# A change to a kernel

A Trainium2 kernel in raw Bass. Each change is traced through the code before it is run; then its result is given, and at the end why.

## The inputs

From the reference program:

~~~python
kernel_name = 'mk_cond_resid_d2_seqx_r4_5b225a'
~~~

The reference program's inputs, by name, type and shape:

~~~text
x: float32 [2, 1024, 256]
cond_1024: float32 [2, 256]
L0_cond_base_layer: float32 [256, 256]
L0_cond_w1: float32 [256, 256]
L0_cond_b1: float32 [256]
L0_cond_w2: float32 [256, 4096]
L0_cond_b2: float32 [4096]
L0_cond_ln_g: float32 [256]
L0_cond_ln_b: float32 [256]
L1_cond_Wx: float32 [256, 256]
L1_cond_Wh: float32 [256, 256]
L1_cond_b: float32 [256]
~~~

## The kernel

This version passes the check below. Parts that the changes do not touch are left out, as marked.

~~~python
from contextlib import ExitStack
import numpy as np
import concourse.bass as bass
from concourse import mybir
F32, F16 = mybir.dt.float32, mybir.dt.float16
ACT, ALU = mybir.ActivationFunctionType, mybir.AluOpType
P = 128
NB = 2
T = 1024
D = 256
NM = D // P
RANK = 8
COLS = NM * NB
BLOCK = 32
HALF = BLOCK // 2
NBLOCK = T // BLOCK
SCALE = 256.0
LN_EPS = 1e-5
A, B = 0, 1
def cond_recurrence(nc, x, cond, base, w1, b1, w2, b2, ln_g, ln_b, wx, wh, b, out):
    ctx = ExitStack()
    with ctx:
        def sb(name, shape, dt=F32):
            return ctx.enter_context(nc.sbuf_tensor(name, shape, dt))
        def pb(name, shape, dt=F32):
            return ctx.enter_context(nc.psum_tensor(name, shape, dt))
        def sem(name):
            return ctx.enter_context(nc.semaphore(name))
        ident = sb("ident", [P, P])
        ident16 = sb("ident16", [P, P], F16)
        wh_f = sb("wh_f", [P, NM, D])
        wx_f = sb("wx_f", [P, NM, D])
# ... lines 33 to 35 left out
        wh_s = sb("wh_s", [P, 2, NM, D], F16)
        wx_s = sb("wx_s", [P, 2, NM, D], F16)
        base_s = sb("base_s", [P, 2, NM, D], F16)
        lay_s = sb("lay_s", [P, 2, NB, NM, D], F16)
# ... lines 40 to 45 left out
        cond_n = sb("cond_n", [NB, D])
        cond_c = sb("cond_c", [P, COLS])
        stats = sb("stats", [NB, 6])
        mv = sb("mv", [NB, 2])
        veps = sb("veps", [NB, 1])
        rstd = sb("rstd", [NB, 2])
        warm = sb("warm", [NB, 1])
        vec_r = sb("vec_r", [3 * NM, P])
        vec_c = sb("vec_c", [P, 3, NM])
        ae = sb("ae", [P, NM, NB])
# ... lines 56 to 63 stand in the diff
        xa_s = sb("xa_s", [NB * 4 * RANK, 2, NB, BLOCK], F16)
        x_in = sb("x_in", [P, P])
        x_f = sb("x_f", [P, BLOCK, NM, NB])
        x_s = sb("x_s", [P, 2, NM, NB, BLOCK], F16)
        y_new = sb("y_new", [P, BLOCK, NM, NB])
        y_cur = sb("y_cur", [P, BLOCK, NM, NB])
        y_s = sb("y_s", [P, 2, BLOCK, NM, NB], F16)
        h_f = sb("h_f", [P, BLOCK, COLS])
        h_pre = sb("h_pre", [P, 2, NM, NB], F16)
        h_rnd = sb("h_rnd", [P, 2, NM, NB], F16)
        h_lo = sb("h_lo", [P, 2, NM, NB], F16)
        o_sum = sb("o_sum", [P, HALF * COLS])
        o_row = sb("o_row", [HALF * COLS, P])
        acc = [pb(f"acc{par}", [P, 512]) for par in range(2)]
        pre = [pb(f"pre{half}", [P, NM, 512]) for half in range(2)]
        p_w = pb("p_w", [P, 512])
        p_f = pb("p_f", [P, 512])
        s_cond, s_vec, s_w1, s_b2, s_base = sem("s_cond"), sem("s_vec"), sem("s_w1"), sem("s_b2"), sem("s_base")
        s_w2 = [sem(f"s_w2_{n}") for n in range(4 * NM)]
        s_wh, s_wx, s_b, s_bw = sem("s_wh"), sem("s_wx"), sem("s_b"), sem("s_bw")
        s_ident = sem("s_ident")
        s_ones = sem("s_ones")
        s_hi = sem("s_hi")
        s_split = sem("s_split")
# ... lines 88 to 96 left out
        s_hid = sem("s_hid")
        s_hidhi = sem("s_hidhi")
        s_w2hi = sem("s_w2hi")
        s_w2lo = sem("s_w2lo")
        s_abcol = sem("s_abcol")
        s_abst = sem("s_abst")
        s_abt = sem("s_abt")
        s_abts = sem("s_abts")
        s_lmm = sem("s_lmm")
        s_basehi = sem("s_basehi")
        s_baselo = sem("s_baselo")
        s_xa = sem("s_xa")
        s_xahi = sem("s_xahi")
        s_xas = sem("s_xas")
        s_layhi = sem("s_layhi")
        s_layer = sem("s_layer")
        s_link = sem("s_link")
        s_sum = [sem("s_sumA"), sem("s_sumB")]
        s_presum = [sem("s_presumA"), sem("s_presumB")]
        s_hpre = [sem("s_hpreA"), sem("s_hpreB")]
        s_hrnd = [sem("s_hrndA"), sem("s_hrndB")]
        s_hf = [sem("s_hfA"), sem("s_hfB")]
# ... lines 119 to 124 stand in the diff
        s_xturn = sem("s_xturn")
        s_xsplit = sem("s_xsplit")
        s_ymm = sem("s_ymm")
        s_ysplit = sem("s_ysplit")
        s_osum = sem("s_osum")
        s_oturn = sem("s_oturn")
        s_orow = sem("s_orow")
        s_store = sem("s_store")
        s_ofree = sem("s_ofree")
        s_own = sem("s_own")
        W2_PIECES = [(q, k) for q in range(4) for k in range(NM)]
        def tile_of_ab(q):
            return slice(q * P * RANK, (q + 1) * P * RANK)
        x_rows = x.rearrange("b t (m p) -> t m b p", p=P)
        out_rows = out.rearrange("b t (m p) -> t m b p", p=P)
        cols = lambda ap: ap.rearrange("p t m b -> p (t m b)")
        def take(eng, s, n):
            eng.wait_ge(s, n)
            eng.sem_clear(s)
        PARTS = [(0, 0), (1, 0), (0, 1), (1, 1)]
        LAYER = [(bb, mo, ki, pw, px) for bb in range(NB) for mo in range(NM) for ki in range(NM) for pw, px in PARTS]
        PRODUCTS = [(mo, None, 0, 0) for mo in range(NM)] + [(mo, ki, pw, py) for mo in range(NM) for ki in range(NM)
# ... lines 147 to 152 stand in the diff
            return slice(at, at + COLS)
        block = ctx.enter_context(nc.Block())
        @block.sync
        def _(sync):
            def load_w2(n):
                q, k = W2_PIECES[n]
# ... lines 159 to 171 stand in the diff
            sync.wait_ge(s_xfree, 1)
            sync.dma_start(x_in[:, :], x_rows[BLOCK:2 * BLOCK]).then_inc(s_xload, 16)
            sync.sem_inc(s_ofree, 1)
            def store(q, t0, more=True):
                sync.wait_ge(s_orow, q + 1)
                sync.dma_start(out_rows[t0], o_row[:, :]).then_inc(s_store, 16)
                sync.wait_ge(s_store, (q + 1) * 16)
                if more:
                    sync.sem_inc(s_ofree, 1)
            with sync.Fori(0, NBLOCK - 2) as i:
                sync.wait_ge(s_xfree, i + 2)
                sync.dma_start(x_in[:, :], x_rows[bass.ds((i + 2) * BLOCK, BLOCK)]).then_inc(s_xload, 16)
                for half in range(2):
                    store(i * 2 + half, bass.ds(i * BLOCK + half * HALF, HALF))
            for q in range(2 * (NBLOCK - 2), 2 * NBLOCK):
                store(q, slice(q * HALF, (q + 1) * HALF), more=q < 2 * NBLOCK - 1)
        @block.gpsimd
        def _(pool):
            nc.gpsimd.memset(ident[:, :], 0.0).then_inc(s_ident, 1)
# ... lines 191 to 203 stand in the diff
            pool.wait_ge(s_b, 16)
            step(1, nc.gpsimd.tensor_scalar(b_row[:, :], b_row[:, :], SCALE, None, ALU.mult))
            step(2, nc.gpsimd.tensor_copy(b_parts[:, 0, :], b_row[:, :]))
            step(3, nc.gpsimd.tensor_sub(b_rest[:, :], b_row[:, :], b_parts[:, 0, :]))
            step(4, nc.gpsimd.tensor_copy(b_parts[:, 1, :], b_rest[:, :]))
            step(5, nc.gpsimd.tensor_sub(b_parts[:, 2, :], b_rest[:, :], b_parts[:, 1, :]))
            pool.wait_ge(s_ones, 2)
            pool.dma_start(b_w[0:3, :], b_parts[0:1, :, :]).then_inc(s_bw, 16)
# ... lines 212 to 221 stand in the diff
                for bb, mo, ki, pw, px in todo:
                    last = nc.tensor.matmul(py[:, mo, bb, :], lay_s[:, pw, bb, ki, mo * P:(mo + 1) * P],
                                            x_s[:, px, ki, bb, :], start=(bb, mo, ki, pw, px) == LAYER[0],
                                            stop=True, skip_group_check=True)
                return last
            def input_products(half, todo):
                t = slice(half * HALF, (half + 1) * HALF)
                for mo, ki, pw, py in todo:
                    dst = pre[half][:, mo, 0:HALF * NB]
                    out_channels = slice(mo * P, (mo + 1) * P)
                    if ki is None:
                        last = nc.tensor.matmul(dst, b_w[:, out_channels], ones[:, :], start=True, stop=True,
                                                skip_group_check=True)
                    else:
                        last = nc.tensor.matmul(dst, wx_s[:, pw, ki, out_channels], y_s[:, py, t, ki, :],
                                                start=False, stop=True, skip_group_check=True)
# ... lines 238 to 243 stand in the diff
            def chain_step(half, u, last=False):
                par = u % 2
                full = acc[par][:, z_cols(half, u)].rearrange("p (m b) -> p m b", b=NB)
                def onto(dst, pw, mo, ki, h):
                    return nc.tensor.matmul(dst, wh_s[:, pw, ki, mo * P:(mo + 1) * P], h[:, par, ki, :],
                                            start=False, stop=True, skip_group_check=True)
                for ki in range(NM):
                    pe.wait_ge(s_hpre[half], NM * u + ki + 1)
                    for mo in range(NM):
                        for pw in range(2):
                            onto(full[:, mo, :], pw, mo, ki, h_pre)
                if not last:
                    pe.wait_ge(s_hrnd[half], u + 1)
                    for mo in range(NM):
                        for ki in range(NM):
                            done = onto(pre[half][:, mo, u * NB:(u + 1) * NB], 0, mo, ki, h_rnd)
                        done.then_inc(s_presum[half], 1)
                pe.wait_ge(s_hlo[half], u + 1)
                for mo, ki in TILES:
# ... lines 263 to 272 stand in the diff
                    if 0 <= fill < 3 and not (last and half == B):
                        if fill == 0 and half == B:
# ... lines 275 to 280 stand in the diff
                    if u == 6 and not first:
                        clear_states(1 - half)
                    if u == 7 and not first:
                        pe.sem_clear(s_hlo[1 - half])
# ... lines 285 to 290 stand in the diff
                            product = layer_products(share(LAYER, 7, u - LAYERS - 1))
                        if u == LAYERS + 5:
                            product.then_inc(s_ymm, 1)
            pe.wait_ge(s_ident, 4)
            pe.wait_ge(s_cond, 16)
            for k in range(NM):
                nc.tensor.transpose(p_w[:, k * NB:(k + 1) * NB], cond_r[:, k * P:(k + 1) * P], ident[0:NB, 0:NB])
            pe.wait_ge(s_vec, 48)
            nc.tensor.transpose(p_w[:, 64:64 + 3 * NM], vec_r[:, :], ident[0:3 * NM, 0:3 * NM]).then_inc(s_turn0, 1)
            pe.wait_ge(s_norm, 1)
            for k in range(NM):
                last = nc.tensor.transpose(acc[0][:, k * NB:(k + 1) * NB], cond_n[:, k * P:(k + 1) * P],
                                           ident[0:NB, 0:NB])
            last.then_inc(s_turn0, 1)
            pe.wait_ge(s_ae, 1)
            pe.wait_ge(s_w1, 16)
            for mo in range(NM):
                for k in range(NM):
# ... lines 309 to 315 stand in the diff
                for pw, ready in ((0, s_w2hi), (1, s_w2lo)):
                    pe.wait_ge(ready, n + 1)
                    for r in range(RANK):
                        c = 64 + (q * RANK + r) * 2 * NB
# ... lines 320 to 326 stand in the diff
                    q = 2 * side + k
                    done = nc.tensor.matmul(pre[A][0:NB * 4 * RANK, bank, k * P:(k + 1) * P],
                                            ab_st[:, q].rearrange("p b s r -> p (b s r)"), ident16[:, :],
# ... lines 330 to 337 stand in the diff
                    for pw, px in PARTS:
# ... lines 339 to 362 stand in the diff
                                               xa_s[:, px, :, :].rearrange("p b t -> p (b t)"),
                                               start=False, stop=True, skip_group_check=True)
            product.then_inc(s_ymm, 1)
            for par in range(2):
                nc.tensor.matmul(acc[par][:, 0:HALF * COLS], ident16[:, :], ident16[:, 0:HALF * COLS], start=True,
                                 stop=True, skip_group_check=True)
            pe.wait_ge(s_abts, 2)
            for bb in range(NB):
# ... lines 371 to 386 stand in the diff
                half_steps(A)
# ... lines 388 to 394 stand in the diff
                nc.scalar.activation(h_pre[:, n % 2, m, :], src, func, scale=scale).then_inc(s_hpre[(n // HALF) % 2], 1)
            def give_h(n, src, func, scale, rounded=True, final=False):
                half = (n // HALF) % 2
                if not final:
                    nc.scalar.activation(p_f[:, 0:COLS], src, func, scale=scale).then_inc(s_hf[half], 1)
                if rounded:
# ... lines 401 to 420 stand in the diff
            def w2_high(n):
                q, k = W2_PIECES[n]
                act.wait_ge(s_w2[n], 16)
                nc.scalar.copy(w2_s[:, 0, k, tile_of_ab(q)], w2_f[:, k, tile_of_ab(q)]).then_inc(s_w2hi, 1)
            for n in range(3):
# ... lines 426 to 428 left out
            for m in range(NM):
                for dst in (hid_s[:, m, 0, :], hid[:, m, :]):
                    last = nc.scalar.activation(dst, p_w[:, 256 + m * NB:256 + (m + 1) * NB], ACT.Gelu, bias=vec_c[:, 2, m:m + 1])
            last.then_inc(s_hidhi, 1)
            def high(dst, src, s):
                act.wait_ge(s, 16)
                nc.scalar.activation(dst[:, 0].rearrange("p k n -> p (k n)"),
                                     src[:, :, :].rearrange("p k n -> p (k n)"), ACT.Copy,
# ... lines 437 to 458 stand in the diff
                half_block(A)
            half_block(B)
            half_block(A)
            half_block(B, last=True)
        @block.vector
        def _(dve):
            px = p_w[:, 0:P].rearrange("p (t m b) -> p m b t", m=NM, b=NB)
            def keep_x():
                take(dve, s_xturn, 1)
                nc.vector.tensor_copy(cols(x_f[:, :, :, :]), p_w[:, 0:P]).then_inc(s_xfree, 1)
            def split_x_high():
                nc.vector.tensor_copy(x_s[:, 0], px).then_inc(s_own, 1)
            def split_x_low():
                dve.wait_ge(s_own, 1)
                nc.vector.tensor_sub(x_s[:, 1], px, x_s[:, 0]).then_inc(s_xsplit, 1)
            def finish_y():
                take(dve, s_ymm, 1)
                py = p_w[:, P:2 * P].rearrange("p (m b t) -> p t m b", m=NM, b=NB)
                nc.vector.scalar_tensor_tensor(y_new[:, :, :, :], x_f[:, :, :, :], 2.0, py,
                                               ALU.mult, ALU.add).then_inc(s_own, 1)
            def split_y_high():
                dve.wait_ge(s_own, 2)
                nc.vector.tensor_copy(cols(y_s[:, 0]), cols(y_new[:, :, :, :])).then_inc(s_own, 1)
            def split_y_low():
                take(dve, s_own, 3)
                nc.vector.tensor_sub(cols(y_s[:, 1]), cols(y_new[:, :, :, :]), cols(y_s[:, 0])).then_inc(s_ysplit, 1)
            def keep_y():
                nc.vector.tensor_copy(cols(y_cur[:, :, :, :]), cols(y_new[:, :, :, :])).then_inc(s_own, 1)
                take(dve, s_own, 1)
            def sum_out(half):
# ... lines 489 to 497 stand in the diff
                at = half * (HALF // 2) * COLS
                full = acc[par][:, at:at + (HALF // 2) * COLS].rearrange("p (t m b) -> p t m b", m=NM, b=NB)
                nc.vector.tensor_copy(full, early).then_inc(s_seed[par], 1)
            def chain_step(half, u):
                par = u % 2
                dve.wait_ge(s_hf[half], u + 1)
# ... lines 504 to 517 stand in the diff
                            sum_out(1 - half)
                        if u == 1:
                            dve.sem_clear(s_hf[1 - half])
                            dve.sem_clear(s_hkeep[1 - half])
                        if u == 2 and half == A:
                            keep_y()
                        if u == 3:
                            row_out()
                    if SEED - 1 <= u < SEED + 1 and not (last and half == B):
                        if u == SEED - 1:
                            take(dve, s_fill, 1)
                        dve.wait_ge(s_hkeep[half], u + 1)
                        seed(1 - half, (u - 1) % 2)
                    if half == B and not last and u == 0:
                        split_y_low()
                    if half == B or last:
                        continue
                    if u == 6:
                        keep_x()
                    if u == 7:
                        split_x_high()
                    if u == LAYERS:
                        split_x_low()
                    if u == LAYERS + 6:
# ... lines 542 to 552 stand in the diff
            linked(nc.vector.tensor_scalar(veps[:, :], mv[:, 1:2], LN_EPS, None, ALU.add))
            dve.sem_inc(s_var, 1)
            dve.wait_ge(s_sqrt, 1)
            linked(nc.vector.reciprocal(rstd[:, 0:1], rstd[:, 1:2]))
            linked(nc.vector.tensor_scalar(rstd[:, 1:2], rstd[:, 0:1], rstd[:, 0:1], veps[:, 0:1], ALU.mult, ALU.mult))
            linked(nc.vector.tensor_scalar(rstd[:, 1:2], rstd[:, 1:2], -0.5, 1.5, ALU.mult, ALU.add))
            linked(nc.vector.tensor_mul(rstd[:, 0:1], rstd[:, 0:1], rstd[:, 1:2]))
            nc.vector.tensor_scalar(cond_n[:, :], cond_r[:, :], mv[:, 0:1], rstd[:, 0:1],
                                    ALU.subtract, ALU.mult).then_inc(s_norm, 1)
            dve.wait_ge(s_turn0, 1)
            nc.vector.tensor_copy(cond_c[:, :], p_w[:, 0:COLS]).then_inc(s_condc, 1)
            nc.vector.tensor_copy(vec_c[:, :, :].rearrange("p v m -> p (v m)"),
                                  p_w[:, 64:64 + 3 * NM]).then_inc(s_vecc, 1)
            dve.wait_ge(s_vecc, 1)
            dve.wait_ge(s_turn0, 2)
            for k in range(NM):
                last = nc.vector.tensor_scalar(ae[:, k, :], acc[0][:, k * NB:(k + 1) * NB], vec_c[:, 0, k:k + 1],
                                               vec_c[:, 1, k:k + 1], ALU.mult, ALU.add)
            last.then_inc(s_ae, 1)
            def w2_low(n):
                q, k = W2_PIECES[n]
                dve.wait_ge(s_w2hi, n + 1)
                nc.vector.tensor_sub(w2_s[:, 1, k, tile_of_ab(q)], w2_f[:, k, tile_of_ab(q)],
# ... lines 576 to 606 stand in the diff
                st = ab_st[:, q].rearrange("p q b s r -> p (q b) s r")
# ... lines 608 to 633 stand in the diff
                half_steps(A)
            half_steps(B)
            half_steps(A, last=True)
# ... lines 637 to 643 stand in the diff
    from concourse.bass_utils import run_bass_kernel_spmd
    ins = dict(x=x, cond=cond_1024, base=L0_cond_base_layer, w1=L0_cond_w1, b1=L0_cond_b1, w2=L0_cond_w2,
               b2=L0_cond_b2, ln_g=L0_cond_ln_g, ln_b=L0_cond_ln_b, wx=L1_cond_Wx, wh=L1_cond_Wh, b=L1_cond_b)
    nc = bacc.Bacc("TRN2", target_bir_lowering=False, num_devices=1)
    arrays, args = {}, {}
# ... lines 649 to 656 left out
~~~

## The check

Each version is built for the chip and then run in the instruction-level simulator with its race detector on. The run must end, and the outputs must be finite and agree with the reference within bounds. A version can fail by a data race, a semaphore race, a deadlock, NaN or inf, wrong values, a read of memory that it has not written, or a refusal by the build. The simulator fills memory that was never written with NaN and refuses most reads of bytes that still belong to an earlier tile. The race detector takes semaphore waits and drains, with what follows from them, as order. Queue order serves between TensorE's matmuls and transposes, except in the row-tile case below; on another engine it does not order a compute instruction's write after an earlier compute instruction's read, whatever the distance. It also counts as data races, when nothing orders them, two engines on one PSUM bank and 32-partition quadrant, reads included; two matmuls from different row tiles of one tiling mode into one bank and quadrant; and two Pool instructions in which different Q7 cores both read or both write the same 16 partitions, the cores being counted from each operand's start partition. A wait on an engine's compute instruction covers its earlier compute instructions. Most reads of SBUF or PSUM bytes last written under another tensor's name are refused, padding included.

## Change 1, to the kernel above

~~~diff
--- before.py
+++ after.py
@@ -56,8 +56,7 @@
         hid = sb("hid", [P, NM, NB])
         hid_s = sb("hid_s", [P, NM, 2, NB], F16)
         w2_s = sb("w2_s", [P, 2, NM, 2 * D * RANK], F16)
-        ab_sum = sb("ab_sum", [P, 4, RANK, NB])
-        b2_c = sb("b2_c", [P, 4, RANK])
+        b2_q = sb("b2_q", [4, P * RANK])
         ab_f = sb("ab_f", [P, 4, NB, RANK])
         ab_st = sb("ab_st", [P, 4, NB, 4, RANK], F16)
         ab_t = sb("ab_t", [NB * 4 * RANK, 4, P], F16)
@@ -119,6 +118,9 @@
         s_hlo = [sem("s_hloA"), sem("s_hloB")]
         s_hkeep = [sem("s_hkeepA"), sem("s_hkeepB")]
         s_fill = sem("s_fill")
+        s_b2turn, s_b2seed = sem("s_b2turn"), sem("s_b2seed")
+        s_xhi0, s_yhi0, s_ylo0, s_yrest = sem("s_xhi0"), sem("s_yhi0"), sem("s_ylo0"), sem("s_yrest")
+        s_laysum = sem("s_laysum")
         s_seed = [sem("s_seed0"), sem("s_seed1")]
         s_xload = sem("s_xload")
         s_xfree = sem("s_xfree")
@@ -147,6 +149,7 @@
                                                              for pw, py in PARTS]
         INPUT = sorted(PRODUCTS, key=lambda product: product[0])
         TILES = [(mo, ki) for mo in range(NM) for ki in range(NM)]
+        BASE = [(bb, c, pw) for bb in range(NB) for c in range(2 * NM) for pw in range(2)]
         FILL, FIRST_FILL, LAYERS, SEED = 2, 6, 8, 10
         def z_cols(half, u):
             at = (half * (HALF // 2) + u // 2) * COLS
@@ -159,13 +162,11 @@
                 sync.dma_start(w2_f[:, k, tile_of_ab(q)], w2[k * P:(k + 1) * P, tile_of_ab(q)]).then_inc(s_w2[n], 16)
             sync.dma_start(cond_r[:, :], cond).then_inc(s_cond, 16)
             load_w2(0)
-            for n, v in enumerate((ln_g, ln_b, b1)):
-                sync.dma_start(vec_r[n * NM:(n + 1) * NM, :], v.rearrange("(m p) -> m p", p=P)).then_inc(s_vec, 16)
             sync.dma_start(w1_f[:, :, :], w1.rearrange("(k p) n -> p k n", p=P)).then_inc(s_w1, 16)
-            load_w2(1)
-            sync.dma_start(x_in[:, :], x_rows[0:BLOCK]).then_inc(s_xload, 16)
-            for n in range(2, len(W2_PIECES)):
+            for n in range(1, len(W2_PIECES)):
                 load_w2(n)
+                if n == 3:
+                    sync.dma_start(x_in[:, :], x_rows[0:BLOCK]).then_inc(s_xload, 16)
             sync.dma_start(base_f[:, :, :], base.rearrange("(k p) n -> p k n", p=P)).then_inc(s_base, 16)
             sync.dma_start(wh_f[:, :, :], wh.rearrange("(k p) n -> p k n", p=P)).then_inc(s_wh, 16)
             sync.dma_start(wx_f[:, :, :], wx.rearrange("(k p) n -> p k n", p=P)).then_inc(s_wx, 16)
@@ -191,13 +192,13 @@
             nc.gpsimd.memset(ident16[:, :], 0.0).then_inc(s_ident, 1)
             nc.gpsimd.memset(ones[:, :], 1.0).then_inc(s_ones, 1)
             nc.gpsimd.memset(b_w[:, :], 0.0).then_inc(s_ones, 1)
-            nc.gpsimd.memset(xa_s[:, :, :, :], 0.0).then_inc(s_ones, 1)
+            nc.gpsimd.memset(ab_st[:, :, :, :, :], 0.0).then_inc(s_ones, 1)
             pool.wait_ge(s_ident, 2)
             for e in (ident, ident16):
                 nc.gpsimd.affine_select(out=e[:, :], in_=e[:, :], compare_op=ALU.not_equal, fill=1.0,
                                         base=0, pattern=[[-1, P]], channel_multiplier=1).then_inc(s_ident, 1)
             pool.dma_start(b_row[:, :], b.rearrange("(a n) -> a n", a=1)).then_inc(s_b, 16)
-            pool.dma_start(b2_c[:, :, :], b2.rearrange("(q p r) -> p q r", q=4, r=RANK)).then_inc(s_b2, 16)
+            pool.dma_start(b2_q[:, :], b2.rearrange("(q n) -> q n", q=4)).then_inc(s_b2, 16)
             def step(n, ins):
                 ins.then_inc(s_bparts, 1)
                 pool.wait_ge(s_bparts, n)
@@ -212,10 +213,12 @@
         @block.tensor
         def _(pe):
             def turn_x():
-                take(pe, s_xload, 16)
+                pe.wait_ge(s_xload, 16)
                 nc.tensor.transpose(p_w[:, 0:P], x_in[:, :], ident[:, :]).then_inc(s_xturn, 1)
-            def turn_out():
-                take(pe, s_osum, 1)
+            def turn_out(last=False):
+                pe.wait_ge(s_osum, 1)
+                if not last:
+                    pe.sem_clear(s_osum)
                 nc.tensor.transpose(p_w[0:HALF * COLS, 0:P], o_sum[:, :], ident[:, :]).then_inc(s_oturn, 1)
             def layer_products(todo):
                 py = p_w[:, P:2 * P].rearrange("p (m b t) -> p m b t", m=NM, b=NB)
@@ -238,6 +241,18 @@
                 return last
             def share(todo, n, k):
                 return todo[k * n:(k + 1) * n]
+            def base_products(todo):
+                for bb, c, pw in todo:
+                    cols_c = slice(c * P, (c + 1) * P)
+                    last = nc.tensor.matmul(pre[B][:, bb, cols_c], ident16[:, :],
+                                            base_s[:, pw].rearrange("p k n -> p (k n)")[:, cols_c],
+                                            start=(bb, c, pw) == BASE[0], stop=True, skip_group_check=True)
+                return last
+            def state_products(todo, h):
+                for pw, mo, ki in todo:
+                    last = nc.tensor.matmul(pre[A][:, mo, 0:NB], wh_s[:, pw, ki, mo * P:(mo + 1) * P], h[:, 0, ki, :],
+                                            start=False, stop=True, skip_group_check=True)
+                return last
             def clear_states(half):
                 pe.sem_clear(s_hpre[half])
                 pe.sem_clear(s_hrnd[half])
@@ -263,10 +278,17 @@
                     done = onto(full[:, mo, :], 0, mo, ki, h_lo)
                 done.then_inc(s_sum[half], 1)
             def half_steps(half, first=False, last=False):
-                for u in range(HALF):
-                    if u >= SEED and u < SEED + 2 and not (last and half == B):
-                        take(pe, s_seed[u % 2], 1)
+                for u in range(1 if first else 0, HALF):
+                    seeded = (SEED <= u < SEED + 2 and not (last and half == B)) or (first and u < 3)
+                    if seeded:
+                        pe.wait_ge(s_seed[u % 2], 1)
                     chain_step(half, u, last=last and half == B and u == HALF - 1)
+                    if seeded:
+                        pe.sem_clear(s_seed[u % 2])
+                    if first and u < 5:
+                        summed = base_products(share(BASE, 2, u + 3))
+                        if u % 2 == 0:
+                            summed.then_inc(s_laysum, 1)
                     if u == 1 and not first:
                         turn_out()
                     fill = u - (FIRST_FILL if first else FILL)
@@ -275,6 +297,7 @@
                             take(pe, s_ysplit, 1)
                         if first and fill == 0:
                             pe.wait_ge(s_layer, 2 * NB)
+                            pe.wait_ge(s_yrest, 1)
                         filled = input_products(1 - half, share(INPUT, 6, fill))
                         if fill == 2:
                             filled.then_inc(s_fill, 1)
@@ -285,6 +308,8 @@
                     if half == A and not last:
                         if u == 5:
                             turn_x()
+                        if u == 7:
+                            pe.sem_clear(s_xload)
                         if u == LAYERS + 1:
                             take(pe, s_xsplit, 1)
                         if LAYERS < u <= LAYERS + 5:
@@ -309,7 +334,15 @@
                     last = nc.tensor.matmul(p_w[:, 256 + mo * NB:256 + (mo + 1) * NB], w1_f[:, k, mo * P:(mo + 1) * P],
                                             ae[:, k, :], start=k == 0, stop=k == NM - 1)
             last.then_inc(s_hmm, 1)
+            pe.wait_ge(s_b2, 16)
+            for r in range(RANK):
+                nc.tensor.transpose(acc[1][:, 64 + 4 * r:64 + 4 * (r + 1)],
+                                    b2_q[:, :].rearrange("q (p r) -> q r p", r=RANK)[:, r, :], ident[0:4, 0:4])
+            pe.wait_ge(s_ones, 3)
+            nc.tensor.matmul(acc[0][:, 64:64 + P], ident16[:, :], ab_st[:, 0:2].rearrange("p q b s r -> p (q b s r)"),
+                             start=True, stop=True, skip_group_check=True).then_inc(s_b2turn, 1)
             pe.wait_ge(s_hid, 1)
+            pe.wait_ge(s_b2seed, 1)
             for n, (q, k) in enumerate(W2_PIECES):
                 if n == 2:
                     turn_x()
@@ -320,7 +353,7 @@
                         w = w2_s[:, pw, k, tile_of_ab(q)].rearrange("p (d r) -> p r d", r=RANK)
                         last = nc.tensor.matmul(acc[0][:, c:c + 2 * NB], w[:, r, :],
                                                 hid_s[:, k].rearrange("p s b -> p (s b)"),
-                                                start=n == 0 and pw == 0 and r == 0, stop=True, skip_group_check=True)
+                                                start=False, stop=True, skip_group_check=True)
             last.then_inc(s_abcol, 1)
             def turn_ab(side, bank):
                 for k in range(NM):
@@ -330,8 +363,7 @@
                                             start=k == 0, stop=True, skip_group_check=True)
                 done.then_inc(s_abt, 1)
             py = p_w[:, P:2 * P].rearrange("p (m c) -> p m c", m=NM)
-            take(pe, s_xsplit, 1)
-            pe.wait_ge(s_basehi, 1)
+            pe.wait_ge(s_xsplit, 1)
             pe.wait_ge(s_baselo, 1)
             for mo in range(NM):
                 for ki in range(NM):
@@ -339,24 +371,23 @@
                         nc.tensor.matmul(py[:, mo, :], base_s[:, pw, ki, mo * P:(mo + 1) * P],
                                          x_s[:, px, ki, :, :].rearrange("p b t -> p (b t)"),
                                          start=mo + ki + pw + px == 0, stop=True, skip_group_check=True)
-            for bb in range(NB):
-                for pw in range(2):
-                    nc.tensor.matmul(pre[B][:, bb, :], ident16[:, :], base_s[:, pw].rearrange("p k n -> p (k n)"),
-                                     start=pw == 0, stop=True, skip_group_check=True)
             pe.wait_ge(s_abst, 1)
             turn_ab(1, 0)
             pe.wait_ge(s_abst, 2)
-            for ki in range(NM):
-                for px in range(2):
-                    xa = nc.tensor.matmul(acc[1][0:NB * 4 * RANK, 0:NB * BLOCK],
-                                          ab_st[:, ki].rearrange("p b s r -> p (b s r)"),
-                                          x_s[:, px, ki, :, :].rearrange("p b t -> p (b t)"),
-                                          start=ki + px == 0, stop=True, skip_group_check=True)
+            for bb in range(NB):
+                rows = slice(bb * 4 * RANK, (bb + 1) * 4 * RANK)
+                for ki in range(NM):
+                    for px in range(2):
+                        xa = nc.tensor.matmul(acc[1][rows, bb * BLOCK:(bb + 1) * BLOCK],
+                                              ab_st[:, ki, bb].rearrange("p s r -> p (s r)"), x_s[:, px, ki, bb, :],
+                                              start=ki + px == 0, stop=True, skip_group_check=True)
             xa.then_inc(s_xa, 1)
             turn_ab(0, 1)
+            base_products(share(BASE, 4, 0))
+            pe.sem_clear(s_xsplit)
+            pe.sem_clear(s_xload)
             pe.wait_ge(s_abts, 1)
-            pe.wait_ge(s_xas, NB)
-            pe.wait_ge(s_ones, 3)
+            pe.wait_ge(s_xas, 1)
             for mo in range(NM):
                 for px in range(2):
                     product = nc.tensor.matmul(py[:, mo, :], ab_t[:, 2 + mo, :],
@@ -371,16 +402,26 @@
                 rows = slice(bb * 4 * RANK, (bb + 1) * 4 * RANK)
                 for k in range(NM):
                     layer = nc.tensor.matmul(pre[B][:, bb, k * D:(k + 1) * D], ab_t[rows, k, :],
-                                             ab_t[rows, 2:4, :].rearrange("p k d -> p (k d)"), start=False, stop=True,
-                                             skip_group_check=True)
+                                             ab_t[rows, 2:4, :].rearrange("p k d -> p (k d)"), start=bb == 1 and k == 0,
+                                             stop=True, skip_group_check=True)
                 layer.then_inc(s_lmm, 1)
-            take(pe, s_ysplit, 1)
-            pe.wait_ge(s_split, 1)
             pe.wait_ge(s_bw, 16)
-            input_products(A, INPUT).then_inc(s_fill, 1)
-            for par in range(2):
-                take(pe, s_seed[par], 1)
-            pe.wait_ge(s_split, 2)
+            input_products(A, [product for product in INPUT if product[1] is None])
+            pe.wait_ge(s_hi, 2)
+            pe.wait_ge(s_hpre[A], NM)
+            state_products([(0, mo, ki) for mo, ki in TILES], h_pre)
+            pe.wait_ge(s_hlo[A], 1)
+            state_products([(0, mo, ki) for mo, ki in TILES], h_lo)
+            pe.wait_ge(s_split, 3)
+            state_products([(1, mo, 0) for mo in range(NM)], h_pre)
+            pe.wait_ge(s_yhi0, 1)
+            input_products(A, [product for product in INPUT if product[1] is not None and product[3] == 0])
+            pe.wait_ge(s_ylo0, 1)
+            input_products(A, [product for product in INPUT if product[1] is not None and product[3] == 1])
+            pe.wait_ge(s_split, 4)
+            for mo in range(NM):
+                state_products([(1, mo, 1)], h_pre).then_inc(s_presum[A], 1)
+            base_products(share(BASE, 4, 1)).then_inc(s_laysum, 1)
             half_steps(A, first=True)
             for _ in range(NBLOCK - 2):
                 half_steps(B)
@@ -388,7 +429,7 @@
             half_steps(B)
             half_steps(A, last=True)
             half_steps(B, last=True)
-            turn_out()
+            turn_out(last=True)
         @block.scalar
         def _(act):
             def give_pre(n, m, src, func, scale):
@@ -401,20 +442,42 @@
                     nc.scalar.activation(h_rnd[:, n % 2].rearrange("p m b -> p (m b)"), src, func,
                                          scale=scale).then_inc(s_hrnd[half], 1)
                 nc.scalar.activation(h_f[:, (n - 1) % BLOCK, :], src, func, scale=scale).then_inc(s_hkeep[half], 1)
+            def layer_high(bb, k, ready, n):
+                act.wait_ge(ready, n)
+                nc.scalar.copy(lay_s[:, 0, bb, k, :], pre[B][:, bb, k * D:(k + 1) * D]).then_inc(s_layhi, 1)
+            def first_step():
+                for m in range(NM):
+                    act.wait_ge(s_presum[A], m + 1)
+                    give_pre(1, m, pre[A][:, m, 0:NB], ACT.Tanh, 1.0 / SCALE)
+                src = pre[A][:, :, 0:NB]
+                nc.scalar.activation(p_f[:, 0:COLS].rearrange("p (m b) -> p m b", b=NB), src, ACT.Tanh,
+                                     scale=1.0 / SCALE).then_inc(s_hf[A], 1)
+                nc.scalar.activation(h_rnd[:, 1], src, ACT.Tanh, scale=1.0 / SCALE).then_inc(s_hrnd[A], 1)
+                nc.scalar.activation(h_f[:, 0, :].rearrange("p (m b) -> p m b", b=NB), src, ACT.Tanh,
+                                     scale=1.0 / SCALE).then_inc(s_hkeep[A], 1)
             def half_block(half, first=False, last=False):
-                for u in range(HALF):
+                for u in range(1 if first else 0, HALF):
                     final = last and u == HALF - 1
                     n = half * HALF + u + 1
                     if not final:
                         for m in range(NM):
                             act.wait_ge(s_presum[half], NM * u + m + 1)
                             give_pre(n, m, pre[half][:, m, u * NB:(u + 1) * NB], ACT.Tanh, 1.0 / SCALE)
-                    act.wait_ge(s_sum[half], u + 1)
+                    act.wait_ge(s_sum[half], u if first else u + 1)
                     give_h(n, acc[u % 2][:, z_cols(half, u)], ACT.Tanh, 1.0 / SCALE,
                            rounded=not (last and u >= HALF - 2), final=final)
                     if u == 1 and not first:
                         act.sem_clear(s_presum[1 - half])
                         act.sem_clear(s_sum[1 - half])
+                    if first and u in (1, 3, 5):
+                        bb, k = divmod((u + 1) // 2, NM)
+                        layer_high(bb, k, s_laysum, (u + 1) // 2)
+                    if first and u == 6:
+                        act.wait_ge(s_yrest, 1)
+                        nc.scalar.copy(y_cur[:, :, :, :].rearrange("p t m b -> p (t m b)"),
+                                       y_new[:, :, :, :].rearrange("p t m b -> p (t m b)"))
+            for n, v in enumerate((ln_g, ln_b, b1)):
+                act.dma_start(vec_r[n * NM:(n + 1) * NM, :], v.rearrange("(m p) -> m p", p=P)).then_inc(s_vec, 16)
             act.wait_ge(s_var, 1)
             nc.scalar.activation(rstd[:, 1:2], veps[:, :], ACT.Sqrt).then_inc(s_sqrt, 1)
             nc.scalar.activation(warm[:, :], veps[:, :], ACT.Gelu)
@@ -437,22 +500,25 @@
                                      scale=SCALE).then_inc(s_hi, 1)
             for n in range(3, len(W2_PIECES)):
                 w2_high(n)
+                if n == 5:
+                    act.wait_ge(s_xturn, 1)
+                    nc.scalar.copy(cols(x_f[:, :, :, :]), p_w[:, 0:P]).then_inc(s_xfree, 1)
+                    nc.scalar.copy(x_s[:, 0], p_w[:, 0:P].rearrange("p (t m b) -> p m b t", m=NM, b=NB)).then_inc(s_xhi0, 1)
             act.wait_ge(s_base, 16)
             nc.scalar.copy(base_s[:, 0].rearrange("p k n -> p (k n)"),
                            base_f[:, :, :].rearrange("p k n -> p (k n)")).then_inc(s_basehi, 1)
-            high(wx_s, wx_f, s_wx)
-            high(wh_s, wh_f, s_wh)
             act.wait_ge(s_condc, 1)
             for m in range(NM):
                 give_pre(0, m, cond_c[:, m * NB:(m + 1) * NB], ACT.Copy, 1.0)
             give_h(0, cond_c[:, :], ACT.Copy, 1.0)
+            high(wx_s, wx_f, s_wx)
+            high(wh_s, wh_f, s_wh)
             for n, side in enumerate((1, 0)):
                 act.wait_ge(s_abt, n + 1)
                 nc.scalar.copy(ab_t[:, 2 * side:2 * side + 2, :].rearrange("p q d -> p (q d)"),
                                pre[A][0:NB * 4 * RANK, n, 0:NM * P]).then_inc(s_abts, 1)
-            for bb in range(NB):
-                act.wait_ge(s_lmm, bb + 1)
-                nc.scalar.copy(lay_s[:, 0, bb].rearrange("p k n -> p (k n)"), pre[B][:, bb, :]).then_inc(s_layhi, 1)
+            layer_high(0, 0, s_lmm, 1)
+            first_step()
             half_block(A, first=True)
             for _ in range(NBLOCK - 2):
                 half_block(B)
@@ -489,9 +555,12 @@
                 steps = slice(half * HALF, (half + 1) * HALF)
                 nc.vector.tensor_add(o_sum[:, :], cols(y_cur[:, steps]),
                                      h_f[:, steps, :].rearrange("p t c -> p (t c)")).then_inc(s_osum, 1)
-            def row_out():
-                take(dve, s_oturn, 1)
-                take(dve, s_ofree, 1)
+            def row_out(last=False):
+                dve.wait_ge(s_oturn, 1)
+                dve.wait_ge(s_ofree, 1)
+                if not last:
+                    dve.sem_clear(s_oturn)
+                    dve.sem_clear(s_ofree)
                 nc.vector.tensor_copy(o_row[:, :], p_w[0:HALF * COLS, 0:P]).then_inc(s_orow, 1)
             def seed(half, par):
                 early = pre[half][:, :, 0:HALF * NB].rearrange("p m (t q b) -> p t q m b", q=2, b=NB)[:, :, par]
@@ -504,14 +573,18 @@
                 nc.vector.tensor_sub(h_lo[:, par].rearrange("p m b -> p (m b)"), p_f[:, 0:COLS],
                                      h_pre[:, par].rearrange("p m b -> p (m b)")).then_inc(s_hlo[half], 1)
             def layer_low(bb, k):
-                dve.wait_ge(s_layhi, bb + 1)
+                dve.wait_ge(s_layhi, bb * NM + k + 1)
                 nc.vector.tensor_sub(lay_s[:, 1, bb, k, :], pre[B][:, bb, k * D:(k + 1) * D],
                                      lay_s[:, 0, bb, k, :]).then_inc(s_layer, 1)
             def half_steps(half, first=False, last=False):
-                for u in range(HALF):
+                for u in range(1 if first else 0, HALF):
                     chain_step(half, u)
-                    if first and u < 2 * NB:
-                        layer_low(u // NM, u % NM)
+                    if first and u == 1:
+                        y_high0(B)
+                        dve.wait_ge(s_yhi0, 2)
+                        y_low0(B, s_yrest)
+                    if first and 2 <= u < 2 + 2 * NB:
+                        layer_low((u - 2) // NM, (u - 2) % NM)
                     if not first:
                         if u == 0:
                             dve.wait_ge(s_hkeep[half], 1)
@@ -542,11 +615,22 @@
                         finish_y()
                     if u == LAYERS + 7:
                         split_y_high()
+            def y_new0(half):
+                t = slice(half * HALF, (half + 1) * HALF)
+                py = p_w[:, P:2 * P].rearrange("p (m b t) -> p t m b", m=NM, b=NB)
+                return nc.vector.scalar_tensor_tensor(y_new[:, t], x_f[:, t], 2.0, py[:, t], ALU.mult, ALU.add)
+            def y_high0(half):
+                t = slice(half * HALF, (half + 1) * HALF)
+                nc.vector.tensor_copy(cols(y_s[:, 0, t]), cols(y_new[:, t])).then_inc(s_yhi0, 1)
+            def y_low0(half, done):
+                t = slice(half * HALF, (half + 1) * HALF)
+                nc.vector.tensor_sub(cols(y_s[:, 1, t]), cols(y_new[:, t]), cols(y_s[:, 0, t])).then_inc(done, 1)
             count = [0]
             def linked(ins):
                 count[0] += 1
                 ins.then_inc(s_link, 1)
                 dve.wait_ge(s_link, count[0])
+            nc.vector.memset(acc[1][0:NB * 4 * RANK, 0:NB * BLOCK], 0.0)
             dve.wait_ge(s_cond, 16)
             linked(nc.vector.bn_stats(stats[:, :], cond_r[:, :]))
             linked(nc.vector.bn_aggr(mv[:, :], stats[:, :]))
@@ -576,31 +660,32 @@
                                      w2_s[:, 0, k, tile_of_ab(q)]).then_inc(s_w2lo, 1)
             for n in range(2):
                 w2_low(n)
+            dve.wait_ge(s_b2turn, 1)
+            pab = acc[0][:, 64:64 + 4 * RANK * 2 * NB].rearrange("p (c s b) -> p s b c", s=2, b=NB)
+            b2_c = acc[1][:, 64:64 + 4 * RANK].rearrange("p (r q) -> p q r", q=4)
+            for bb in range(NB):
+                seeded = nc.vector.tensor_copy(pab[:, 1, bb].rearrange("p (q r) -> p q r", r=RANK), b2_c)
+            seeded.then_inc(s_b2seed, 1)
             dve.wait_ge(s_hidhi, 1)
             nc.vector.tensor_sub(hid_s[:, :, 1, :], hid[:, :, :], hid_s[:, :, 0, :]).then_inc(s_hid, 1)
-            def low(dst, src, n):
-                dve.wait_ge(s_hi, n + 1)
-                nc.vector.scalar_tensor_tensor(
-                    dst[:, 1].rearrange("p k n -> p (k n)"), src[:, :, :].rearrange("p k n -> p (k n)"), SCALE,
-                    dst[:, 0].rearrange("p k n -> p (k n)"), ALU.mult, ALU.subtract).then_inc(s_split, 1)
+            def low(dst, src, k, n):
+                dve.wait_ge(s_hi, n)
+                nc.vector.scalar_tensor_tensor(dst[:, 1, k, :], src[:, k, :], SCALE, dst[:, 0, k, :],
+                                               ALU.mult, ALU.subtract).then_inc(s_split, 1)
             for n in range(2, len(W2_PIECES)):
                 w2_low(n)
-                if n == 4:
-                    keep_x()
-                    split_x_high()
-                    split_x_low()
+                if n == 5:
+                    dve.wait_ge(s_xhi0, 1)
+                    nc.vector.tensor_sub(x_s[:, 1], px, x_s[:, 0]).then_inc(s_xsplit, 1)
             dve.wait_ge(s_basehi, 1)
             nc.vector.tensor_sub(base_s[:, 1].rearrange("p k n -> p (k n)"), base_f[:, :, :].rearrange("p k n -> p (k n)"),
                                  base_s[:, 0].rearrange("p k n -> p (k n)")).then_inc(s_baselo, 1)
-            dve.wait_ge(s_b2, 16)
+            chain_step(A, 0)
+            low(wx_s, wx_f, 0, 1)
             dve.wait_ge(s_abcol, 1)
-            pab = acc[0][:, 64:64 + 4 * RANK * 2 * NB].rearrange("p (c s b) -> p s c b", s=2, b=NB)
-            linked(nc.vector.tensor_add(ab_sum[:, :, :, :].rearrange("p q r b -> p (q r) b"), pab[:, 1],
-                                        b2_c[:, :, :].rearrange("p q r -> p (q r)").unsqueeze(2)
-                                        .broadcast_to([P, 4 * RANK, NB])))
             for bb in range(NB):
-                last = nc.vector.tensor_add(ab_f[:, :, bb, :], ab_sum[:, :, :, bb],
-                                            pab[:, 0, :, bb].rearrange("p (q r) -> p q r", r=RANK))
+                last = nc.vector.tensor_reduce(ab_f[:, :, bb, :], pab[:, :, bb].rearrange("p s (q r) -> p q r s", r=RANK),
+                                               mybir.AxisListType.X, ALU.add)
             linked(last)
             for side, hi, lo in ((1, slice(0, 4, 2), slice(1, 4, 2)), (0, slice(0, 2), slice(2, 4))):
                 q = slice(2 * side, 2 * side + 2)
@@ -608,26 +693,24 @@
                 full = ab_f[:, q].rearrange("p q b r -> p (q b) r").unsqueeze(2).broadcast_to([P, 2 * NB, 2, RANK])
                 linked(nc.vector.tensor_copy(st[:, :, hi, :], full))
                 nc.vector.tensor_sub(st[:, :, lo, :], full, st[:, :, hi, :]).then_inc(s_abst, 1)
-            def rows_of(bb):
-                return slice(bb * 4 * RANK, (bb + 1) * 4 * RANK)
-            dve.wait_ge(s_ones, 3)
+            low(wx_s, wx_f, 1, 1)
             dve.wait_ge(s_xa, 1)
-            for bb in range(NB):
-                nc.vector.tensor_copy(xa_s[rows_of(bb), 0, bb, :],
-                                      acc[1][rows_of(bb), bb * BLOCK:(bb + 1) * BLOCK]).then_inc(s_xahi, 1)
-            for bb in range(NB):
-                dve.wait_ge(s_xahi, bb + 1)
-                nc.vector.tensor_sub(xa_s[rows_of(bb), 1, bb, :], acc[1][rows_of(bb), bb * BLOCK:(bb + 1) * BLOCK],
-                                     xa_s[rows_of(bb), 0, bb, :]).then_inc(s_xas, 1)
-            low(wx_s, wx_f, 0)
-            finish_y()
-            split_y_high()
-            split_y_low()
-            low(wh_s, wh_f, 1)
-            take(dve, s_fill, 1)
-            for par in range(2):
+            xa = acc[1][0:NB * 4 * RANK, 0:NB * BLOCK].rearrange("p (b t) -> p b t", b=NB)
+            linked(nc.vector.tensor_copy(xa_s[:, 0], xa))
+            nc.vector.tensor_sub(xa_s[:, 1], xa, xa_s[:, 0]).then_inc(s_xas, 1)
+            low(wh_s, wh_f, 0, 2)
+            dve.wait_ge(s_ymm, 1)
+            linked(y_new0(A))
+            y_high0(A)
+            dve.wait_ge(s_yhi0, 1)
+            y_low0(A, s_ylo0)
+            low(wh_s, wh_f, 1, 2)
+            y_new0(B).then_inc(s_link, 1)
+            dve.sem_clear(s_ymm)
+            dve.wait_ge(s_presum[A], NM)
+            for par in (1, 0):
                 seed(A, par)
-            keep_y()
+            dve.wait_ge(s_link, count[0] + 1)
             half_steps(A, first=True)
             for _ in range(NBLOCK - 2):
                 half_steps(B)
@@ -637,7 +720,7 @@
             half_steps(B, last=True)
             dve.wait_ge(s_hkeep[A], 1)
             sum_out(B)
-            row_out()
+            row_out(last=True)
 def kernel(x, cond_1024, L0_cond_base_layer, L0_cond_w1, L0_cond_b1, L0_cond_w2, L0_cond_b2, L0_cond_ln_g,
            L0_cond_ln_b, L1_cond_Wx, L1_cond_Wh, L1_cond_b):
     import concourse.bacc as bacc
~~~

### Trace

**Step 1. Hunks in order.**
- Buffers: `ab_sum` and `b2_c` go, and `b2_q` [4, 1024] comes (4 KiB per partition).
- Semaphores added: `s_b2turn, s_b2seed, s_xhi0, s_yhi0, s_ylo0, s_yrest, s_laysum`. `BASE` has 2*4*2 = 16 entries.
- SP: the `vec_r` loads leave this queue, and the first x load moves to after `load_w2(3)`.
- Pool: it zeroes `ab_st` instead of `xa_s`, and b2 is loaded contiguously.
- PE helpers: `turn_x` waits on `s_xload` without clearing it. `turn_out` clears conditionally. `base_products` and `state_products` are new.
- PE `half_steps`: starts at u=1 when first, with later clears of `s_seed` and of `s_xload` (at u == 7).
- PE setup: b2 transposes into `acc[1]`, a zero matmul into `acc[0]`, per-bb xa matmuls, clears of `s_xsplit` and `s_xload`, and a first step computed in `pre[A]`.
- ACT: `vec_r` DMAs, `layer_high`, `first_step`, and the first x copied to `x_f` and `x_s[:, 0]`.
- DVE: memset of `acc[1]`, b2 seed, reduce for `ab_f`, per-k `low`, half-block y, and `row_out` clears.

**Step 2. b2 path.** Is `acc[1]` touched by two engines at once? The DVE memset of `acc[1][0:64, 0:64]` precedes the `ae` work on DVE. PE passes `pe.wait_ge(s_ae, 1)` before its b2 transposes into columns 64:96.

DVE then waits `s_b2turn`, reads `acc[1]` and writes `acc[0]`. PE does not go on to the w2 products until `pe.wait_ge(s_b2seed, 1)`. The two engines are ordered.

Is the seed kept? The zero matmul into `acc[0][:, 64:192]` with start=True sets the written bits on those 128 columns. The Trainium skill's PSUM page says VectorE writes leave the bits alone, so the products with `start=False` add onto b2 in s=1 and onto 0 in s=0. Element (q, p, r) of b2 lands at column 64+4r+q of row p, which the `(r q) -> q r` view reads back correctly.

**Step 3. `ab_st` zeroes and xa.** Pool's memset is the third `s_ones` increment, and PE waits for 3 before reading it. DVE overwrites `ab_st` only after `s_abcol`, which PE raises after that read, so the removed DVE wait on `s_ones` is replaced.

The xa matmuls write partitions 0:32 with columns 0:32, and partitions 32:64 with columns 32:64. Each start=True clears only its own quadrant's bits, not data, so the off-diagonal blocks keep the memset zeros. `xa_s` is fully written by the two DVE instructions.

**Step 4. First x: semaphore `s_xload`.** PE order in setup: at n == 2 of the w2 loop, `turn_x()` runs `pe.wait_ge(s_xload, 16)` and the transpose. The value stays 16. Much later, after `turn_ab(0, 1)` and `base_products(share(BASE, 4, 0))`, PE runs `pe.sem_clear(s_xload)`.

What orders the second load's increments against that clear? SP runs `sync.wait_ge(s_xfree, 1)` and then the load of block 1 with `.then_inc(s_xload, 16)`. `s_xfree` becomes 1 from ACT at n == 5: `nc.scalar.copy(cols(x_f...), p_w[:, 0:P]).then_inc(s_xfree, 1)`. That needs only `s_xturn` and w2 pieces up to 5.

The clear needs `s_abst` >= 2, which follows `s_abcol`, all eight w2 pieces and `chain_step(A, 0)`. No wait by SP follows the clear. The second load's +16 can therefore fall before, during or after it.

**Step 5. Consequence.** If the load lands before the clear, the value goes 16, 32, 0. `turn_x` at u == 5 of the first A half then waits for 16, while the next load needs `s_xfree` >= 2 from a later `keep_x`. If it lands after, the value is 16. Either way the clear is unordered with the increment. In the version before, `take` cleared `s_xload` ahead of the transpose that leads to `s_xfree`, which gave that order; this change removed it.

**Step 6. The same clear in the loop.** `turn_x` is at u == 5 and `pe.sem_clear(s_xload)` at u == 7. DVE's `keep_x` at u == 6 raises `s_xfree`. Before that its `chain_step(A, 6)` waits `s_hf[A]` >= 7, which comes from ACT's step after PE's step 5. It says nothing about PE's u == 7. SP may issue the next load, and its increments are not ordered after the u == 7 clear either.

**Step 7. `s_xturn`.** Setup formerly used `keep_x()`, whose `take(dve, s_xturn, 1)` reset it. That call is gone from DVE's setup. ACT's replacement is `act.wait_ge(s_xturn, 1)` with no clear, and no printed line clears it before the main steps.

So `s_xturn` stands at 1 when the first A half starts. At u == 6 `keep_x` waits for 1, which the setup transpose already met, while PE's transpose at u == 5 raises it to 2. `chain_step(A, 6)` is ordered after PE's chain step 5, but `turn_x` is issued after that step. The wait can pass early, and the clear is unordered with the second increment. `keep_x` would also read `p_w[:, 0:P]` beside the PE transpose, a possible bank conflict that follows from the same wait.

**Step 8. Other clears.** The setup clear of `s_xsplit` is followed by its next increment at DVE u == 8, which depends on PE's later steps, so it is ordered. `s_ymm` is cleared by DVE before its seeds, and PE waits `s_seed` before later products. In `turn_out` and `row_out` the clear still stands before the consumer's own increment.

**Step 9. First step counts.** ACT's `first_step` waits `s_presum[A]` 1 and 2, raised per mo by the last `state_products`. PE then starts at u = 1, and ACT waits `s_sum[A]` >= u, that is 1 after PE's first chain step. `s_laysum` reaches 1 in setup, then 2, 3 and 4 at u = 0+, 2 and 4. Since the loop starts at u = 1, only u = 2 and 4 add, giving 3 in all, which matches ACT's needs 1, 2, 3. The `BASE` shares cover 0:4, 4:8, then 8:16 over u = 1..4.

**Step 10. Forecast.** The earliest fault on the printed lines is the delayed clear of `s_xload` in setup, with no order against the second x load's increments. `s_xturn` follows, left at 1, so a later wait can be met by a stale increment. Both hold on every schedule as missing order. A hang would be a timing-dependent consequence. A semaphore race is expected.

Verdict before the run: it fails with a semaphore race (chance of passing: 4 in 100).

### Result

The version failed with a semaphore race.

~~~text
SemaphoreRace: PE (I-373) clears semaphore 171:s_xload from 32 to 0 but is not ordered after these increments of it, which may then land after it:
  SP (I-67) (incremented it to 32)
~~~

## Trying a fix

Step 4 found it: I-373 is the setup clear of `s_xload`, I-67 the second load raising it to 32. Steps 6 and 7 hold too. Clears must precede SP's release. Beyond the message, unordered shared-bank accesses to `pre[A]` and `pre[B]` need waits.

~~~diff
--- before.py
+++ after.py
@@ -214,5 +214,5 @@
         def _(pe):
             def turn_x():
-                pe.wait_ge(s_xload, 16)
+                take(pe, s_xload, 16)
                 nc.tensor.transpose(p_w[:, 0:P], x_in[:, :], ident[:, :]).then_inc(s_xturn, 1)
             def turn_out(last=False):
@@ -309,6 +309,4 @@
                         if u == 5:
                             turn_x()
-                        if u == 7:
-                            pe.sem_clear(s_xload)
                         if u == LAYERS + 1:
                             take(pe, s_xsplit, 1)
@@ -386,5 +384,4 @@
             base_products(share(BASE, 4, 0))
             pe.sem_clear(s_xsplit)
-            pe.sem_clear(s_xload)
             pe.wait_ge(s_abts, 1)
             pe.wait_ge(s_xas, 1)
@@ -422,5 +419,7 @@
             for mo in range(NM):
                 state_products([(1, mo, 1)], h_pre).then_inc(s_presum[A], 1)
+            pe.wait_ge(s_layhi, 1)
             base_products(share(BASE, 4, 1)).then_inc(s_laysum, 1)
+            pe.wait_ge(s_seed[0], 1)
             half_steps(A, first=True)
             for _ in range(NBLOCK - 2):
@@ -470,7 +469,7 @@
                         act.sem_clear(s_presum[1 - half])
                         act.sem_clear(s_sum[1 - half])
-                    if first and u in (1, 3, 5):
-                        bb, k = divmod((u + 1) // 2, NM)
-                        layer_high(bb, k, s_laysum, (u + 1) // 2)
+                    if first and u in (1, 4):
+                        for k in range(1 if u == 1 else 0, NM):
+                            layer_high(u // 4, k, s_laysum, 1 + u // 2)
                     if first and u == 6:
                         act.wait_ge(s_yrest, 1)
@@ -502,5 +501,5 @@
                 w2_high(n)
                 if n == 5:
-                    act.wait_ge(s_xturn, 1)
+                    take(act, s_xturn, 1)
                     nc.scalar.copy(cols(x_f[:, :, :, :]), p_w[:, 0:P]).then_inc(s_xfree, 1)
                     nc.scalar.copy(x_s[:, 0], p_w[:, 0:P].rearrange("p (t m b) -> p m b t", m=NM, b=NB)).then_inc(s_xhi0, 1)
@@ -574,5 +573,5 @@
                                      h_pre[:, par].rearrange("p m b -> p (m b)")).then_inc(s_hlo[half], 1)
             def layer_low(bb, k):
-                dve.wait_ge(s_layhi, bb * NM + k + 1)
+                dve.wait_ge(s_layhi, (bb + 1) * NM)
                 nc.vector.tensor_sub(lay_s[:, 1, bb, k, :], pre[B][:, bb, k * D:(k + 1) * D],
                                      lay_s[:, 0, bb, k, :]).then_inc(s_layer, 1)
@@ -708,5 +707,5 @@
             y_new0(B).then_inc(s_link, 1)
             dve.sem_clear(s_ymm)
-            dve.wait_ge(s_presum[A], NM)
+            dve.wait_ge(s_hkeep[A], 2)
             for par in (1, 0):
                 seed(A, par)
~~~

Both clears now precede the work that releases the next increment: `s_xload` before the transpose, `s_xturn` before ACT raises `s_xfree`. Seeding follows `first_step`, and PE's chain follows both seeds. On `pre[B]`, ACT reads each bank after PE's base sums, DVE after ACT. `s_layhi` reaches 2 at u == 1 and 4 at u == 4; DVE's low half of u == 4 waits for 4 after its chain step, so no cycle appears. Another hidden bank or clear fault is the risk. Chance of passing: 73 in 100.

The patched version passed the check.

The run confirms the patched version as a whole, in the simulator and not on a chip. The early clears cure the reported race. The `pre[A]` and `pre[B]` waits follow the bank rule, but no run tested them alone; they give up the overlap of the seeds with `first_step` and some overlap of the layer reads. In the forecast, "ACT reads each bank after PE's base sums" is false for `layer_high(0, 0, s_lmm, 1)`, which reads bank 0 between two shares.

## Why change 1 failed

The rule behind the message is that a clear and each increment of its semaphore need an order, with the increment either before the clear or after it. Before the change, `take` cleared `s_xload` ahead of the transpose, and SP could start the next load only behind that transpose, through `s_xturn` and `s_xfree`.

A chip could be harmed too (not run). The Trainium skill's DMA page says a DMA's increments land engine by engine, so the late clear can erase all or part of block 1's count. The `turn_x` at u == 5 then waits for 16 that this load no longer supplies; only a later load could meet it, after overwriting `x_in`.

The trace in hindsight. The trace's forecast of a semaphore race was right, and step 4 decided it.

A false phrase: step 9's `s_laysum` "then 2, 3 and 4" should be 2 and 3, at u = 2 and 4; the same step then gets 3.

The failing run settles step 4 only. Step 6's u == 7 clear and step 7's stale `s_xturn` follow from the code but were not reported. The patched version has neither: that clear is gone, and ACT takes `s_xturn` before it raises `s_xfree`.

Step 9 checked counts but not banks. It missed that ACT's `layer_high(0, 0, s_lmm, 1)` reads `pre[B]` bank 0 while `base_products(share(BASE, 4, 1))` may write it, and that DVE's seeds read `pre[A]` beside ACT's `first_step`. It also missed ACT's `layer_high` at u == 3, which reads `pre[B]` bank 1 after `s_laysum` 2 while PE's base products of u == 3 and 4 may still write that bank, and DVE's `layer_low`, which can read a bank while ACT reads its other half. These are likely further races; no run reported them, and the patch orders them all.

Step 4's "needs only" is too strong: ACT reaches n == 5 behind its earlier waits too, such as the one on `s_var`, and behind lines 426 to 428, which are left out. None of the printed waits depends on the clear, so the conclusion stands.

To carry over. When a clear of a DMA semaphore is moved from right after its wait to later on, check whether anything issued in between lets the next DMA start. If so, its increments are unordered with the clear unless something before the clear, such as a wait, covers them; a clear put back ahead of the instruction that releases the next DMA restores the order.
